# Prologue schedule of the projection-bias path: bias matmuls issued apart from the ScalarE copy and DMA that turn the row into columns

A Trainium2 kernel in raw Bass, reviewed for correctness before it was run.

## The reference

~~~python
import numpy as np
import jax
import jax.numpy as jnp
def _softmax(x, axis=-1):
    return jax.nn.softmax(x, axis=axis)
def _gelu(x):
    return jax.nn.gelu(x, approximate=True)
def _silu(x):
    return jax.nn.silu(x)
def _sigmoid(x):
    return jax.nn.sigmoid(x)
def _layernorm(x, axis=-1, eps=1e-05):
    m = jnp.mean(x, axis=axis, keepdims=True)
    v = jnp.var(x, axis=axis, keepdims=True)
    return (x - m) / jnp.sqrt(v + eps)
def _scatter_add(tgt, idx, src, axis=0):
    return tgt.at[idx].add(src)
def _segment_sum(src, seg, n):
    return jax.ops.segment_sum(src, seg, n)
kernel_name = 'mk_xattn_seq_d1_seqx_r2_432b35'
def setup_inputs(seed: int=0):
    np.random.seed(seed)
    _w = jnp.asarray
    def _rec_inputs():
        import jax
        import jax.numpy as jnp
        _rk = jax.random.key(seed)
        x = -0.0005207 + 1.001 * jax.random.normal(jax.random.fold_in(_rk, 1), (16, 256, 512), jnp.float32)
        _lenS = 256 - jax.random.randint(jax.random.fold_in(_rk, 7), (16,), 0, max(1, 256 // 4) + 1, jnp.int32)
        _lenS2 = 256 - jax.random.randint(jax.random.fold_in(_rk, 8), (16,), 0, max(1, 256 // 4) + 1, jnp.int32)
        _ctx_1024P = jax.random.normal(jax.random.fold_in(_rk, 11), (16, 16, 512), jnp.float32)
        _ctx_1024c = jax.random.dirichlet(jax.random.fold_in(_rk, 511), 0.3 * jnp.ones((16,), jnp.float32), (16, 256))
        _ctx_1024t = jnp.einsum('bsk,bkd->bsd', _ctx_1024c, _ctx_1024P)
        _ctx_1024t = _ctx_1024t * jax.lax.rsqrt(jnp.mean(jnp.square(_ctx_1024t)) + 1e-12) * 0.953939
        ctx_1024 = 4.13588e-05 + 0.999923 * (_ctx_1024t + 0.3 * jax.random.normal(jax.random.fold_in(_rk, 611), (16, 256, 512), jnp.float32))
        fside_BxSx2_0 = jax.random.uniform(jax.random.fold_in(_rk, 13), (16, 256, 2), jnp.float32, 0.0, 0.999707)
        fside_BxS2x2_0 = jax.random.uniform(jax.random.fold_in(_rk, 14), (16, 256, 2), jnp.float32, 0.0, 0.999884)
        _validS = jnp.arange(256)[None, :] < _lenS[:, None]
        _validS2 = jnp.arange(256)[None, :] < _lenS2[:, None]
        _causal = jnp.tril(jnp.ones((256, 256), dtype=bool))
        mask_BxS2_bf1 = jnp.ones((16, 256), dtype=bool)
        return (x, ctx_1024, fside_BxSx2_0, fside_BxS2x2_0, mask_BxS2_bf1)
    x, ctx_1024, fside_BxSx2_0, fside_BxS2x2_0, mask_BxS2_bf1 = _rec_inputs()
    def _L0_xattn_setup():
        import jax, jax.numpy as jnp
        import numpy as np
        LN_EPS = 1e-05
        def _ln(x, g, b):
            mu = jnp.mean(x, axis=-1, keepdims=True)
            var = jnp.var(x, axis=-1, keepdims=True)
            return (x - mu) * jax.lax.rsqrt(var + LN_EPS) * g + b
        key = jax.random.key(seed)
        ks = jax.random.split(key, 16)
        B, L, T, D, H = (4, 256, 1024, 512, 16)
        Dh = D * 4
        s = 0.02
        return {'queries': jax.random.normal(ks[0], (B, L, D), jnp.float32), 'tokens': jax.random.normal(ks[1], (B, T, D), jnp.float32), 'token_mask': jnp.ones((B, T), jnp.bool_), 'query_coords': jax.random.uniform(ks[2], (B, L, 2), jnp.float32), 'token_coords': jax.random.uniform(ks[3], (B, T, 2), jnp.float32), 'q_norm_g': jnp.ones((D,), jnp.float32), 'q_norm_b': jnp.zeros((D,), jnp.float32), 'kv_norm_g': jnp.ones((D,), jnp.float32), 'kv_norm_b': jnp.zeros((D,), jnp.float32), 'in_proj_w': jax.random.normal(ks[4], (3 * D, D), jnp.float32) * s, 'in_proj_b': jnp.zeros((3 * D,), jnp.float32), 'out_proj_w': jax.random.normal(ks[5], (D, D), jnp.float32) * s, 'out_proj_b': jnp.zeros((D,), jnp.float32), 'spatial_scale': jnp.ones((H,), jnp.float32), 'spatial_offset': jnp.zeros((H,), jnp.float32), 'mlp_norm_g': jnp.ones((D,), jnp.float32), 'mlp_norm_b': jnp.zeros((D,), jnp.float32), 'mlp_w1': jax.random.normal(ks[6], (Dh, D), jnp.float32) * s, 'mlp_b1': jnp.zeros((Dh,), jnp.float32), 'mlp_w2': jax.random.normal(ks[7], (D, Dh), jnp.float32) * s, 'mlp_b2': jnp.zeros((D,), jnp.float32)}
    _L0_xattn_all = _L0_xattn_setup()
    _L0_xattn_in = {k: v for k, v in _L0_xattn_all.items() if k in ('q_norm_g', 'q_norm_b', 'kv_norm_g', 'kv_norm_b', 'in_proj_w', 'in_proj_b', 'out_proj_w', 'out_proj_b', 'spatial_scale', 'spatial_offset', 'mlp_norm_g', 'mlp_norm_b', 'mlp_w1', 'mlp_b1', 'mlp_w2', 'mlp_b2')}
    del _L0_xattn_all
    return {'x': x, 'ctx_1024': ctx_1024, 'fside_BxSx2_0': fside_BxSx2_0, 'fside_BxS2x2_0': fside_BxS2x2_0, 'mask_BxS2_bf1': mask_BxS2_bf1, 'L0_xattn_q_norm_g': _L0_xattn_in['q_norm_g'], 'L0_xattn_q_norm_b': _L0_xattn_in['q_norm_b'], 'L0_xattn_kv_norm_g': _L0_xattn_in['kv_norm_g'], 'L0_xattn_kv_norm_b': _L0_xattn_in['kv_norm_b'], 'L0_xattn_in_proj_w': _L0_xattn_in['in_proj_w'], 'L0_xattn_in_proj_b': _L0_xattn_in['in_proj_b'], 'L0_xattn_out_proj_w': _L0_xattn_in['out_proj_w'], 'L0_xattn_out_proj_b': _L0_xattn_in['out_proj_b'], 'L0_xattn_spatial_scale': _L0_xattn_in['spatial_scale'], 'L0_xattn_spatial_offset': _L0_xattn_in['spatial_offset'], 'L0_xattn_mlp_norm_g': _L0_xattn_in['mlp_norm_g'], 'L0_xattn_mlp_norm_b': _L0_xattn_in['mlp_norm_b'], 'L0_xattn_mlp_w1': _L0_xattn_in['mlp_w1'], 'L0_xattn_mlp_b1': _L0_xattn_in['mlp_b1'], 'L0_xattn_mlp_w2': _L0_xattn_in['mlp_w2'], 'L0_xattn_mlp_b2': _L0_xattn_in['mlp_b2']}
def reference(x, ctx_1024, fside_BxSx2_0, fside_BxS2x2_0, mask_BxS2_bf1, L0_xattn_q_norm_g, L0_xattn_q_norm_b, L0_xattn_kv_norm_g, L0_xattn_kv_norm_b, L0_xattn_in_proj_w, L0_xattn_in_proj_b, L0_xattn_out_proj_w, L0_xattn_out_proj_b, L0_xattn_spatial_scale, L0_xattn_spatial_offset, L0_xattn_mlp_norm_g, L0_xattn_mlp_norm_b, L0_xattn_mlp_w1, L0_xattn_mlp_b1, L0_xattn_mlp_w2, L0_xattn_mlp_b2):
    import jax
    import jax.numpy as jnp
    def _L0_xattn_ref(queries, tokens, token_mask, query_coords, token_coords, q_norm_g, q_norm_b, kv_norm_g, kv_norm_b, in_proj_w, in_proj_b, out_proj_w, out_proj_b, spatial_scale, spatial_offset, mlp_norm_g, mlp_norm_b, mlp_w1, mlp_b1, mlp_w2, mlp_b2):
        import jax, jax.numpy as jnp
        import numpy as np
        LN_EPS = 1e-05
        def _ln(x, g, b):
            mu = jnp.mean(x, axis=-1, keepdims=True)
            var = jnp.var(x, axis=-1, keepdims=True)
            return (x - mu) * jax.lax.rsqrt(var + LN_EPS) * g + b
        B, L, D = queries.shape
        T = tokens.shape[1]
        H = spatial_scale.shape[0]
        hd = D // H
        q = _ln(queries, q_norm_g, q_norm_b)
        kv = _ln(tokens, kv_norm_g, kv_norm_b)
        qp = q @ in_proj_w[:D].T + in_proj_b[:D]
        kp = kv @ in_proj_w[D:2 * D].T + in_proj_b[D:2 * D]
        vp = kv @ in_proj_w[2 * D:].T + in_proj_b[2 * D:]
        qh = qp.reshape(B, L, H, hd).transpose(0, 2, 1, 3)
        kh = kp.reshape(B, T, H, hd).transpose(0, 2, 1, 3)
        vh = vp.reshape(B, T, H, hd).transpose(0, 2, 1, 3)
        scores = jnp.einsum('bhld,bhtd->bhlt', qh, kh) / np.sqrt(hd).astype(np.float32)
        diff = query_coords[:, :, None, :] - token_coords[:, None, :, :]
        dist = jnp.sqrt(jnp.maximum(jnp.sum(diff * diff, axis=-1), 0.0))
        bias = -spatial_scale[None, :, None, None] * dist[:, None] + spatial_offset[None, :, None, None]
        scores = scores + bias
        key_padding = ~token_mask
        scores = jnp.where(key_padding[:, None, None, :], -jnp.inf, scores)
        attn = jax.nn.softmax(scores, axis=-1)
        attn_out = jnp.einsum('bhlt,bhtd->bhld', attn, vh)
        attn_out = attn_out.transpose(0, 2, 1, 3).reshape(B, L, D)
        attn_out = attn_out @ out_proj_w.T + out_proj_b
        x = queries + attn_out
        h = _ln(x, mlp_norm_g, mlp_norm_b)
        h = jax.nn.gelu(h @ mlp_w1.T + mlp_b1, approximate=False)
        x = x + (h @ mlp_w2.T + mlp_b2)
        return x
    x = _L0_xattn_ref(x, ctx_1024, mask_BxS2_bf1, fside_BxSx2_0, fside_BxS2x2_0, L0_xattn_q_norm_g, L0_xattn_q_norm_b, L0_xattn_kv_norm_g, L0_xattn_kv_norm_b, L0_xattn_in_proj_w, L0_xattn_in_proj_b, L0_xattn_out_proj_w, L0_xattn_out_proj_b, L0_xattn_spatial_scale, L0_xattn_spatial_offset, L0_xattn_mlp_norm_g, L0_xattn_mlp_norm_b, L0_xattn_mlp_w1, L0_xattn_mlp_b1, L0_xattn_mlp_w2, L0_xattn_mlp_b2)
    return x
_drawn_inputs = setup_inputs
def setup_inputs(seed=0):
    import zlib
    import numpy as np
    out = dict(_drawn_inputs(seed))
    spreads = {'L0_xattn_q_norm_g': (1.0, 0.6),
     'L0_xattn_q_norm_b': (0.0, 2.0),
     'L0_xattn_kv_norm_g': (1.0, 0.6),
     'L0_xattn_kv_norm_b': (0.0, 0.42),
     'L0_xattn_in_proj_b': (0.0, 0.1),
     'L0_xattn_out_proj_b': (0.0, 0.1),
     'L0_xattn_spatial_scale': (1.0, 0.6),
     'L0_xattn_spatial_offset': (0.0, 2.0),
     'L0_xattn_mlp_norm_g': (1.0, 0.2),
     'L0_xattn_mlp_norm_b': (0.0, 0.348),
     'L0_xattn_mlp_b1': (0.0, 0.1),
     'L0_xattn_mlp_b2': (0.0, 0.1)}
    factors = {'fside_BxSx2_0': 8.0, 'fside_BxS2x2_0': 8.0}
    for name, (base, spread) in spreads.items():
        noise = np.random.default_rng([zlib.crc32(name.encode()), seed]).standard_normal(out[name].shape)
        drawn = base * np.exp(spread * noise) if base else spread * noise
        out[name] = jnp.asarray(drawn.astype(out[name].dtype))
    for name, factor in factors.items():
        out[name] = (out[name] * factor).astype(out[name].dtype)
    return out
~~~

## The kernel before

This version passed the check below.

Parts that the change does not touch are left out, as marked.

~~~python
from contextlib import ExitStack
import concourse.bass as bass
from concourse import mybir
F32 = mybir.dt.float32
F32R = mybir.dt.float32r
BF16 = mybir.dt.bfloat16
F16 = mybir.dt.float16
U8 = mybir.dt.uint8
ALU = mybir.AluOpType
ACT = mybir.ActivationFunctionType
P = 128
LN_EPS = 1e-05
P_SCALE = 2.0 ** 14
HI, LO = 0, 1
PASSES = ((HI, HI), (HI, LO), (LO, HI))
PV_PASSES = ((0, 0), (0, 1), (0, 2), (1, 0), (1, 1))
class Signal:
    def __init__(self, sem, step=1):
        self.sem, self.step, self.count = sem, step, 0
class Queue:
    def __init__(self):
        self.ops, self.seen = [], {}
# ... lines 23 to 40 left out
def build_block(nc, x, ctx, tok_xy, q_xy, mask, w_qkv, w_o, w_1, w_2, cols, b_o, b_2, sp_scale, sp_offset, out, x1_dram):
    B, L, D = x.shape
    T = ctx.shape[1]
    H = sp_scale.shape[1]
    HD = D // H
    FF = w_1.shape[1]
    KT = D // P
    LC, TC = L // P, T // P
    HG, HPG = H // 4, 4
    MT = FF // P
    N_ITEMS = B * H
    GROUP_TOK = 512
    N_GROUPS = B * L // GROUP_TOK
    GT = GROUP_TOK // P
    SCORE_SCALE = float(HD) ** -0.5
    assert (L, T, D, HD, KT, HG) == (256, 256, 512, 32, 4, 4)
    es = ExitStack()
    with es:
        ARENA, ARENA_END = 16512, 229344
# ... lines 60 to 83 left out
        SOFT_RING, PT_RING, STACK_RING = 7, 6, 3
# ... lines 85 to 99 left out
        dist = sb("dist", [P, 2, LC, T], F32)
        attnT = sb("attnT", [P, 2, 2, HG, L], F32R)
        w_o_sb = sb("w_o_sb", [P, 2, KT, D], F32R)
        mask_u8 = sb("mask_u8", [P, T], U8)
        mask_row = sb("mask_row", [P, 2, T], F32)
        w_stage = [sb(f"w_stage{i}", [P, KT, D], F32, off) for i, off in enumerate((at["attnT"], at["attnT"] + KT * D * 4, at["pT"]))]
        bias_row = sb("bias_row", [P, 3, D], F32, at["v_parts"] + TC * 3 * D * 2)
        bias_w = sb("bias_w", [P, 3 * KT], F32)
        CHUNKS, CHUNK = MT // 4, 4
        chunk_bytes = 2 * KT * CHUNK * P * 4
        w_1_sb = [sb(f"w_1_{c}", [P, 2, KT, CHUNK * P], F32R, at["w_qkv_sb"] + c * chunk_bytes) for c in range(CHUNKS)]
        w_2_at = (at["stack"] + chunk_bytes // 2, at["soft"], at["soft"] + chunk_bytes, at["w_o_sb"])
        w_2_sb = [sb(f"w_2_{c}", [P, 2, CHUNK, D], F32R, off) for c, off in enumerate(w_2_at)]
        w_1_raw = [sb(f"w_1_raw{c}", [P, KT, CHUNK * P], F32, at[f"w_1_{c}"] + chunk_bytes // 2) for c in range(CHUNKS)]
        w_2_raw = [sb(f"w_2_raw{c}", [P, CHUNK, D], F32, off + chunk_bytes // 2) for c, off in enumerate(w_2_at)]
        hT = [sb(f"hT{g}", [P, 2, KT, GROUP_TOK], F32R, off)
              for g, off in enumerate((at["w_qkv_sb"] + CHUNKS * chunk_bytes, at["attnT"]))]
        x1_g = [sb(f"x1_g{g}", [P, GT, D], F32, off) for g, off in enumerate((at["raw"], at["soft"] + 2 * chunk_bytes))]
        x1_n = sb("x1_n", [P, 2, D], F32, at["tok_rows"])
        b_2_sb = sb("b_2", [P, D], F32, at["x1_g1"] + GT * D * 4)
        hid_bytes = 2 * GROUP_TOK * 4
        hid = [sb(f"hid{i}", [P, 2, GROUP_TOK], F32R, off)
               for i, off in enumerate((at["stack"], at["stack"] + hid_bytes, at["qk_parts"]))]
        gelu = sb("gelu", [P, 2, GROUP_TOK], F32, at["qk_parts"] + hid_bytes)
        assert at["w_1_0"] + CHUNKS * chunk_bytes + 2 * KT * GROUP_TOK * 4 <= at["raw"] and at["b_2"] + D * 4 <= at["attnT"]
        assert at["w_2_0"] + chunk_bytes <= at["qk_parts"] and at["gelu"] + 2 * GROUP_TOK * 4 <= at["soft"]
        def bank(name):
            return es.enter_context(nc.psum_tensor(name, [P, 512], F32))
        ps_s = [bank("ps_s0"), bank("ps_s1")]
        ps_pt = [bank("ps_pt0"), bank("ps_pt1")]
        ps_pv = bank("ps_pv")
        ps_tr = bank("ps_tr")
        ps_qk = bank("ps_qk")
        ps_vo = bank("ps_vo")
        def sig(name, step=1):
            return Signal(es.enter_context(nc.semaphore(name)), step)
        def dsig(name):
            return sig(name, 16)
        pe, act, dve, pool, sp = Queue(), Queue(), Queue(), Queue(), Queue()
        s_cols, s_small, s_bo = dsig("s_cols"), dsig("s_small"), dsig("s_bo")
        cols_in = sp.do(lambda e: e.dma_start(cols_sb[:], cols), s_cols)
        G_Q, B_Q, G_KV, B_KV, B_IN, G_M, B_M, B_1 = 0, 4, 8, 12, 16, 28, 32, 36
        s_id, s_cst = sig("s_id"), sig("s_cst")
        SMALL = ((scale_neg[:], sp_scale.to_broadcast([P, H])), (offset_sb[:], sp_offset.to_broadcast([P, H])), (q_neg[:], q_xy))
        pool.wait(pool.do(lambda e: e.memset(ident[:], 0.0), s_id))
        ident_done = pool.do(lambda e: e.affine_select(out=ident[:], in_=ident[:], compare_op=ALU.not_equal, fill=1.0,
                                                       base=0, pattern=[[-1, P]], channel_multiplier=1), s_id)
        pool.wait(ident_done)
        ones_done = pool.do(lambda e: e.memset(stack[96:97, :, :, 0, :].bitcast(F32), 1.0), s_id)
        pool.wait(ones_done)
        half_done = pool.do(lambda e: e.memset(neg_half[:], -0.5), s_id)
        dve.wait(cols_in)
        gq_done = dve.do(lambda e: e.tensor_scalar(gq[:], cols_sb[:, G_Q:G_Q + KT], SCORE_SCALE, None, ALU.mult), s_cst)
        s_raw = [dsig(f"s_raw{i}") for i in range(4)]
        s_st, s_ag, s_ve, s_rs, s_ap = sig("s_st"), sig("s_ag"), sig("s_ve"), sig("s_rs"), sig("s_ap")
        s_xtr, s_xhi, s_xlo = sig("s_xtr"), sig("s_xhi"), sig("s_xlo")
        s_qk, s_qkhi, s_qklo = sig("s_qk"), sig("s_qkhi"), sig("s_qklo")
        s_stack = [dsig(f"s_stack{i}") for i in range(4)]
        s_v, s_va, s_vr, s_vb, s_vc = [sig(n) for n in ("s_v", "s_va", "s_vr", "s_vb", "s_vc")]
        s_xy, s_sq, s_d2, s_dist = dsig("s_xy"), sig("s_sq"), sig("s_d2"), sig("s_dist")
        s_mu, s_mrow = dsig("s_mu"), sig("s_mrow")
        s_bias, s_score, s_max, s_exp, s_inv, s_norm = [sig(n) for n in ("s_bias", "s_score", "s_max", "s_exp", "s_inv", "s_norm")]
        s_t, s_pthi, s_ptlo, s_pv, s_y, s_ahi, s_alo = [sig(n) for n in ("s_t", "s_pthi", "s_ptlo", "s_pv", "s_y", "s_ahi", "s_alo")]
        s_o, s_res, s_x1 = sig("s_o"), dsig("s_res"), sig("s_x1")
        s_x1st = dsig("s_x1st")
        done = {}
        FIRST_USE = ("xlo_last", "qklo_last", "vo_free", "vc_last", "x1st_last", "gy_last")
        def got(*key):
            if key not in done and (key[0] in FIRST_USE or any(i < 0 for i in key[1:])):
                return None
            return done[key]
        CTX, X = 1, 0
        x_rows = x.rearrange("b (c p) d -> (b c) p d", p=P)
        c_rows = ctx.rearrange("b (c p) d -> (b c) p d", p=P)
        SEC_Q, SEC_K, SEC_V, SEC_O = range(4)
        STAGE = {SEC_Q: 1, SEC_K: 0, SEC_V: 2, SEC_O: 0}
        s_w = [dsig(f"s_w{sec}") for sec in range(4)]
        s_w_hi, s_w_lo = sig("s_w_hi"), sig("s_w_lo")
        s_brow, s_brow_sb, s_bcol_in, s_bcol = sig("s_brow"), sig("s_brow_sb"), dsig("s_bcol_in"), sig("s_bcol")
        ps_brow = {SEC_Q: ps_s[0], SEC_K: ps_s[1], SEC_V: ps_pt[0]}
        def small_load():
            for dst, src in SMALL:
                done["small_in",] = sp.do(lambda e, d=dst, s=src: e.dma_start(d, s), s_small)
            done["bo",] = sp.do(lambda e: e.dma_start(b_o_sb[:], b_o.to_broadcast([P, D])), s_bo)
        def small_negate():
            dve.wait(got("small_in"))
            dve.do(lambda e: e.tensor_scalar(scale_neg[:], scale_neg[:], -1.0, None, ALU.mult), s_cst)
            done["small",] = dve.do(lambda e: e.tensor_scalar(q_neg[:], q_neg[:], -1.0, None, ALU.mult), s_cst)
        def weight_load(sec):
            src = w_o if sec == SEC_O else w_qkv[:, sec * D:(sec + 1) * D]
            sp.wait(*(got("wlo", SEC_K), got("brow", SEC_K)) if sec == SEC_O else ())
            done["win", sec] = sp.do(lambda e: e.dma_start(w_stage[STAGE[sec]][:], src.rearrange("(k p) n -> p k n", p=P)), s_w[sec])
        def weight_bias(sec):
            pe.wait(got("win", sec), cols_in)
            b_ln = B_Q if sec == SEC_Q else B_KV
            for k in range(KT):
                mm = lambda e, k=k: e.matmul(
                    ps_brow[sec][0:1, :], cols_sb[:, b_ln + k:b_ln + k + 1],
                    w_stage[STAGE[sec]][:, k, :].rearrange("p (m q) -> p q m", m=KT), start=(k == 0), stop=(k == KT - 1))
                done["brow", sec] = pe.do(mm, s_brow if k == KT - 1 else None)
            act.wait(got("brow", sec))
            row = bias_row[0:1, sec, :]
            copied = act.do(lambda e: e.activation(row, ps_brow[sec][0:1, :], ACT.Copy), s_brow_sb)
            sp.wait(copied)
            done["bcol_in", sec] = sp.do(lambda e: e.dma_start(bias_w[:, sec * KT:(sec + 1) * KT], row), s_bcol_in)
        def bias_column(sec):
            part = slice(sec * KT, (sec + 1) * KT)
            dve.wait(got("bcol_in", sec))
            r = dve.do(lambda e: e.tensor_tensor(bias_qkv[:, part], bias_w[:, part], cols_sb[:, B_IN + sec * KT:B_IN + (sec + 1) * KT], ALU.add), s_bcol)
            if sec == SEC_Q:
                dve.wait(r)
                r = dve.do(lambda e: e.tensor_scalar(bias_qkv[:, part], bias_qkv[:, part], SCORE_SCALE, None, ALU.mult), s_bcol)
            done["bcol", sec] = r
        def weight_split(sec, k):
            raw_w = w_stage[STAGE[sec]][:, k, :]
            hi, lo = [w_o_sb[:, part, k, :] if sec == SEC_O else w_qkv_sb[:, part, k, sec * D:(sec + 1) * D] for part in (HI, LO)]
            g = {SEC_Q: gq[:, k:k + 1], SEC_O: 1.0}.get(sec, cols_sb[:, G_KV + k:G_KV + k + 1])
            act.wait(got("win", sec), gq_done)
            hi_done = act.do(lambda e: e.activation(hi, raw_w, ACT.Copy, scale=g), s_w_hi)
            dve.wait(hi_done)
            done["wlo", sec] = dve.do(lambda e: e.scalar_tensor_tensor(
                out=lo, in0=raw_w, scalar=g, in1=hi.bitcast(F32), op0=ALU.mult, op1=ALU.subtract), s_w_lo)
        def load_tile(b, i):
            src = (x_rows if i < 2 else c_rows)[b * 2 + i % 2]
            sp.wait(got("xtr", b - 1, i))
            done["raw", b, i] = sp.do(lambda e: e.dma_start(raw[:, i, :], src), s_raw[i])
        def load_geometry(b):
            sp.wait(got("sq", b - 1))
            done["xy", b] = sp.do(lambda e, b=b: e.dma_start(
                tok_rows[:], tok_xy[b:b + 1].to_broadcast([P, 2, T])), s_xy)
            sp.wait(got("mrow_conv", b - 1))
            done["mask", b] = sp.do(lambda e, b=b: e.dma_start(mask_u8[96:97, :], mask[b:b + 1, :]), s_mu)
        def norm_stats(b, i):
            dve.wait(got("raw", b, i), got("ap", b - 1, i), got("rstd", b - 1, i // 2))
            st = dve.do(lambda e: e.bn_stats(stats[:, i, :], raw[:, i, :]), s_st)
            dve.wait(st)
            done["ag", b, i] = dve.do(lambda e: e.bn_aggr(mean_var[:, i, :], stats[:, i, :]), s_ag)
        def norm_eps(b, which):
            pair = slice(2 * which, 2 * which + 2)
            dve.wait(got("ag", b, 2 * which + 1), got("rstd", b - 1, which))
            done["ve", b, which] = dve.do(lambda e: e.tensor_scalar(
                var_eps[:, pair], mean_var[:, pair, 1], LN_EPS, None, ALU.add), s_ve)
        def norm_rstd(b, which):
            pair = slice(2 * which, 2 * which + 2)
            pool.wait(got("ve", b, which), half_done, got("ap", b - 1, 2 * which + 1))
            done["rstd", b, which] = pool.do(lambda e: e.tensor_tensor(rstd[:, pair], var_eps[:, pair], neg_half[:, pair], ALU.pow), s_rs)
        def norm_apply(b, i):
            dve.wait(got("rstd", b, i // 2))
            done["ap", b, i] = dve.do(lambda e: e.tensor_scalar(
                raw[:, i, :], raw[:, i, :], mean_var[:, i, 0:1], rstd[:, i:i + 1], ALU.subtract, ALU.mult), s_ap)
        def x_transpose(b, i):
            pe.wait(got("ap", b, i), got("xlo_last"), ident_done)
            for k in range(KT):
                tr = lambda e, i=i, k=k: e.transpose(ps_tr[:, k * P:(k + 1) * P], raw[:, i, k * P:(k + 1) * P], ident[:])
                last = pe.do(tr, s_xtr if k == KT - 1 else None)
            done["xtr", b, i] = last
        def x_parts(b, i):
            ring, which, tok = b % 2, i // 2, (i % 2) * P
            src = ps_tr[:].rearrange("p (k t) -> p k t", k=KT)
            hi = xT[:, ring, which, HI, :, tok:tok + P]
            lo = xT[:, ring, which, LO, :, tok:tok + P]
            act.wait(got("xtr", b, i), got("qk", 4 * (b - 2) + 3, 1), got("vproj", b - 2, 1))
            hi_done = act.do(lambda e, o=hi, s=src: e.activation(o, s, ACT.Copy), s_xhi)
            dve.wait(hi_done)
            done["xlo", b, i] = done["xlo_last",] = dve.do(lambda e, o=lo, s=src, h=hi: e.tensor_tensor(
                o, s, h.bitcast(F32), ALU.subtract), s_xlo)
        def qk_steps(G, which):
            b, hg = divmod(G, HG)
            ring = b % 2
            steps = []
            for k in range(KT):
                for wp, xp in PASSES:
                    first, last = (k, wp, xp) == (0, 0, 0), (k, wp, xp) == (KT - 1,) + PASSES[-1]
                    col = which * D + hg * P
                    mm = lambda e, k=k, wp=wp, xp=xp, f=first, l=last, c=col: e.matmul(
                        ps_qk[:, which * L:(which + 1) * L], w_qkv_sb[:, wp, k, c:c + P], xT[:, ring, which, xp, k, :], start=f, stop=l)
                    def step(mm=mm, f=first, l=last):
                        if f:
                            pe.wait(got("xlo", b, 2 * which + 1), got("qklo_last"), got("wlo", SEC_Q), got("wlo", SEC_K))
                        r = pe.do(mm, s_qk if l else None)
                        if l:
                            done["qk", G, which] = r
                    steps.append(step)
            return steps
        def qk_split(G):
            src, col, hi_of, lo_of = [], [], [], []
            for which in range(2):
                src.append(ps_qk[:, which * L:(which + 1) * L])
                col.append(bias_qkv[:, which * KT + G % HG:which * KT + G % HG + 1])
                his = slice(0, 2) if which else slice(1, 3)
                hi_of.append(qk_parts[:, his, which, :])
                lo_of.append(qk_parts[:, 2 if which else 0, which, :])
            act.wait(got("qk", G, 1), got("stack", G - 1), got("bcol", SEC_Q), got("bcol", SEC_K))
            for which in range(2):
                twice = src[which].rearrange("p (o l) -> p o l", o=1).to_broadcast([P, 2, L])
                hi_done = act.do(lambda e, o=hi_of[which], i=twice, c=col[which]: e.activation(o, i, ACT.Identity, bias=c), s_qkhi)
            dve.wait(hi_done)
            for which in range(2):
                done["qklo", G] = done["qklo_last",] = dve.do(
                    lambda e, o=lo_of[which], i=src[which], h=qk_parts[:, 1, which, :], c=col[which]: e.scalar_tensor_tensor(
                        out=o, in0=i, scalar=c, in1=h.bitcast(F32), op0=ALU.add, op1=ALU.subtract), s_qklo)
# ... lines 301 to 317 left out
        def v_steps(b, tt):
            ring = b % 2
            steps = []
            for k in range(KT):
                for xp, wp in PASSES:
# ... lines 323 to 325 left out
                    def step(mm=mm, f=first, l=last):
                        if f:
                            pe.wait(got("xlo", b, 3), got("vo_free"), got("wlo", SEC_V))
                        r = pe.do(mm, s_v if l else None)
                        if l:
                            done["vproj", b, tt] = r
                    steps.append(step)
            return steps
        def v_split(b, tt):
            first = v_parts[:, b % 2, tt, 0, :]
            act.wait(got("vproj", b, tt), got("pv", 4 * (b - 2) + 3), got("bcol_in", SEC_V) if b == 1 else None)
            va = act.do(lambda e: e.activation(first, ps_vo[:], ACT.Copy), s_va)
            dve.wait(va, got("vc_last"))
# ... lines 339 to 356 left out
        def dist_floor(b):
            dve.wait(got("d2", b))
            d = dist[:, b % 2, :, :]
            done["d2max", b] = dve.do(lambda e: e.tensor_scalar(d, d, 0.0, None, ALU.max), s_d2)
        def dist_sqrt(b):
            d = dist[:, b % 2, :, :]
# ... lines 363 to 369 left out
        def scores(i):
            b, h = divmod(i, H)
            ring, j = (i // 4) % STACK_RING, i % 4
            pe.wait(got("stack", i // 4), got("max", i - 2))
            for lc in range(LC):
                mm = lambda e, lc=lc: e.matmul(ps_s[i % 2][:, lc * T:(lc + 1) * T], stack[0:97, ring, j, 0, lc * P:(lc + 1) * P],
                                               stack[0:97, ring, j, 1, :], start=True, stop=True)
                r = pe.do(mm, s_score if lc == LC - 1 else None)
            done["score", i] = r
        def score_max(i):
            dve.wait(got("score", i), got("bias", i), got("exp", i - SOFT_RING))
            for lc in range(LC):
                done["max", i] = done["max", i, lc] = dve.do(lambda e, lc=lc: e.tensor_tensor_reduce(
                    soft[:, i % SOFT_RING, lc, :], ps_s[i % 2][:, lc * T:(lc + 1) * T], soft[:, i % SOFT_RING, lc, :], -1.0, 3.0e38,
                    ALU.add, ALU.min, neg_max[:, i % SOFT_RING, lc:lc + 1]), s_max)
        def exps(i):
            act.wait(got("inv", i - SOFT_RING))
            for lc in range(LC):
                act.wait(got("max", i, lc))
                done["exp", i] = act.do(lambda e, lc=lc: e.activation(
                    soft[:, i % SOFT_RING, lc, :], soft[:, i % SOFT_RING, lc, :], ACT.Exp, scale=-1.0, bias=neg_max[:, i % SOFT_RING, lc:lc + 1],
# ... lines 391 to 399 left out
        def p_transpose(i):
            pe.wait(got("norm", i), got("ptlo", i - 2))
            for tc in range(TC):
                for lc in range(LC):
                    tr = lambda e, tc=tc, lc=lc: e.transpose(
                        ps_pt[i % 2][:, tc * L + lc * P:tc * L + (lc + 1) * P], soft[:, i % SOFT_RING, lc, tc * P:(tc + 1) * P], ident[:])
                    r = pe.do(tr, s_t if (tc, lc) == (TC - 1, LC - 1) else None)
            done["t", i] = r
        def p_parts(i):
            hi, lo = pT[:, i % PT_RING, 0, :], pT[:, i % PT_RING, 1, :]
            act.wait(got("t", i), got("pv", (i - PT_RING) // 4) if i >= PT_RING else None)
            hi_done = act.do(lambda e: e.activation(hi, ps_pt[i % 2][:], ACT.Copy), s_pthi)
            dve.wait(hi_done)
            done["ptlo", i] = dve.do(lambda e: e.tensor_tensor(lo, ps_pt[i % 2][:], hi, ALU.subtract), s_ptlo)
        ROUNDS = [(tc, pp, vp) for tc in range(TC) for pp, vp in PV_PASSES]
        def attend(G):
            b, hg = divmod(G, HG)
            pe.wait(got("ptlo", 4 * G + 3), got("v", b, 1), got("y", G - 1))
            for n, (tc, pp, vp) in enumerate(ROUNDS):
                for j in range(HPG):
                    h = hg * HPG + j
                    mm = lambda e, tc=tc, pp=pp, vp=vp, j=j, h=h, n=n: e.matmul(
                        ps_pv[32 * j:32 * j + 32, 0:L], v_parts[:, b % 2, tc, vp, h * HD:(h + 1) * HD],
                        pT[:, (4 * G + j) % PT_RING, pp, tc * L:(tc + 1) * L], start=(n == 0), stop=(n == len(ROUNDS) - 1))
                    r = pe.do(mm, s_pv if (n, j) == (len(ROUNDS) - 1, HPG - 1) else None)
            done["pv", G] = r
        def attn_scale(G):
            hg = G % HG
            dve.wait(got("pv", G), got("alo", G - 1), got("bcol", SEC_V))
            done["y", G] = dve.do(lambda e: e.tensor_scalar(
                attn_y[:], ps_pv[:, 0:L], 1.0 / P_SCALE, bias_qkv[:, 2 * KT + hg:2 * KT + hg + 1], ALU.mult, ALU.add), s_y)
# ... lines 431 to 439 left out
        def o_steps(b, tt):
            steps = []
            for k in range(KT):
                for ap_, wp in PASSES:
# ... lines 444 to 446 left out
                    def step(mm=mm, f=first, l=last):
                        if f:
                            pe.wait(got("alo", 4 * b + 3), got("vo_free"), got("wlo", SEC_O))
                        r = pe.do(mm, s_o if l else None)
                        if l:
                            done["oproj", b, tt] = r
# ... lines 453 to 472 left out
        LAST_G, LAST_B, LAST_I = B * HG - 1, B - 1, B * H - 1
# ... lines 474 to 502 left out
        def g_load(g):
            for i in range(GT):
                sp.wait(*[got("x1st", 2 * g + 1, tt) for tt in range(2)], got("gst", g - 2, i),
                        *(got("xtr", LAST_B, n) for n in range(4)) if g == 0 else (got("pv", LAST_G), got("bias", LAST_I)))
                done["gin", g, i] = sp.do(lambda e, i=i: e.dma_start(x1_g[g % 2][:, i, :], x1_dram[g * GT + i]), s_g[g % 2 * 4 + i])
        def g_bias(g, i):
# ... lines 509 to 522 left out
        def g_apply(g, i):
            prev = (g, i - 2) if i >= 2 else (g - 1, i + 2)
            dve.wait(got("grs", g), got("glo", *prev), got("sq", LAST_B), got("d2", LAST_B))
            done["gap", g, i] = dve.do(lambda e: e.tensor_scalar(
                x1_n[:, i % 2, :], x1_g[g % 2][:, i, :], mean_var[:, i, 0:1], rstd[:, i:i + 1], ALU.subtract, ALU.mult), s_gap)
        def g_transpose(g, i):
            bank = ps_tr if g == 0 else ps_pv
            pe.wait(got("gap", g, i), got("gy_last"), got("xlo_last"), got("y", LAST_G) if g else None)
            for k in range(KT):
                tr = lambda e, k=k: e.transpose(bank[:, k * P:(k + 1) * P], x1_n[:, i % 2, k * P:(k + 1) * P], ident[:])
                done["gtr", g, i] = pe.do(tr, s_gtr if k == KT - 1 else None)
        def g_affine(g, i):
            bank = ps_tr if g == 0 else ps_pv
            dve.wait(got("gtr", g, i))
            for k in range(KT):
# ... lines 538 to 540 left out
        def g_parts(g, i):
            src = x1_n[:, i % 2, :].rearrange("p (k t) -> p k t", k=KT)
            hi, lo = [hT[g % 2][:, part, :, i * P:(i + 1) * P] for part in (HI, LO)]
            act.wait(got("gy", g, i), got("m1", (g - 2) * MT + MT - 1),
                     *((got("qk", LAST_G, 1), got("vproj", LAST_B, 1)) if g == 0 else (got("oproj", LAST_B, 1),)))
            hi_done = act.do(lambda e: e.activation(hi, src, ACT.Copy), s_ghi)
            pool.wait(hi_done)
# ... lines 548 to 552 left out
        def mlp_up(s):
            g, m = divmod(s, MT)
            pe.wait(got("glo", g, GT - 1), got("w1lo", m // CHUNK), got("gelu", s - 2), got("qklo_last"), got("gy", 0, GT - 1))
            for k in range(KT):
                for wp, xp in PASSES:
                    first, last = (k, wp, xp) == (0, 0, 0), (k, wp, xp) == (KT - 1,) + PASSES[-1]
                    mm = lambda e, k=k, wp=wp, xp=xp, f=first, l=last: e.matmul(
                        ps_m1[s % 2][:], w_1_sb[m // CHUNK][:, wp, k, m % CHUNK * P:(m % CHUNK + 1) * P],
                        hT[g % 2][:, xp, k, :], start=f, stop=l)
                    done["m1", s] = pe.do(mm, s_m1 if last else None)
        def mlp_gelu(s):
            m = s % MT
# ... lines 565 to 572 left out
        def mlp_down(s):
            g, m = divmod(s, MT)
            pe.wait(got("hlo", s), got("w2lo", m), got("max", LAST_I), got("ptlo", LAST_I))
            for i in range(GT):
                if m == 0:
                    pe.wait(got("out", g - 1, i))
                for hp, wp in PASSES:
                    mm = lambda e, i=i, hp=hp, wp=wp: e.matmul(
                        ps_acc[i][:], hid[s % 3][:, hp, i * P:(i + 1) * P], w_2_sb[m // CHUNK][:, wp, m % CHUNK, :],
                        start=(m == 0 and (hp, wp) == PASSES[0]), stop=(m == MT - 1 and (hp, wp) == PASSES[-1]))
                    done["m2", s] = pe.do(mm, s_m2 if (hp, wp) == PASSES[-1] else None)
                if m == MT - 1:
                    tile = x1_g[g % 2][:, i, :]
# ... lines 586 to 599 left out
            if g == 1 and m == 0:
                w2_split(MT - 1)
            if 8 <= m < 12:
                g_bias2(g, m - 8)
            if g + 1 < N_GROUPS:
                if m == 4:
                    g_load(g + 1)
                if m in (6, 7):
                    g_bias(g + 1, 2 * (m - 6))
                    g_bias(g + 1, 2 * (m - 6) + 1)
                if m in (7, 8):
                    g_stats(g + 1, 2 * (m - 7))
                    g_stats(g + 1, 2 * (m - 7) + 1)
                if m == 9:
                    g_eps(g + 1)
                    g_rstd(g + 1)
                if m == 10:
                    g_apply(g + 1, 0)
                    g_apply(g + 1, 1)
                if 12 <= m < 14:
                    g_apply(g + 1, m - 10)
                if 11 <= m < 15:
                    g_transpose(g + 1, m - 11)
                    g_affine(g + 1, m - 11)
                    g_parts(g + 1, m - 11)
        def mlp_step(q):
            s, second = divmod(q, 2)
            if second:
                if 0 <= s - 2:
                    mlp_down(s - 2)
            elif s < N_GROUPS * MT:
                mlp_up(s)
                mlp_gelu(s)
                mlp_side(s)
        fill_vo, fill_qk = [], []
        ITEM, GROUP, BATCH = 1, HPG, H
        def v_fill(b, tt):
            fill_vo.extend(v_steps(b, tt))
        def fill(queue, n):
            for step in queue[:n]:
                step()
            del queue[:n]
        TILES = (2, 3, 0, 1)
        def tiles(first, step):
            return [(BATCH, first + 4 * n, lambda b, i=i: step(b, i)) for n, i in enumerate(TILES)]
        def halves(first, step, apart=4):
            return [(BATCH, first + apart * n, lambda b, n=n: step(b, n)) for n in range(2)]
        def v_halves(first, step):
            return [(BATCH, first + 4 * n, lambda b, n=n: step(b, n) if b else None) for n in range(2)]
        schedule = [
            (ITEM, -1, scores),
            (ITEM, 0, score_max),
            (ITEM, 2, inverse),
            (ITEM, 5, p_parts),
            (GROUP, -7, qk_split),
            (GROUP, -7, stack_copies),
            *v_halves(-10, v_split),
            *halves(30, add_residual),
            *tiles(-25, x_parts),
            (GROUP, 11, attn_scale),
            (ITEM, 1, exps),
            *v_halves(-9, v_second),
            (GROUP, 12, attn_hi),
            *tiles(-36, norm_stats),
            (BATCH, -31, lambda b: norm_eps(b, CTX)),
            (BATCH, -30, lambda b: norm_rstd(b, CTX)),
            (BATCH, -23, lambda b: norm_eps(b, X)),
            (BATCH, -22, lambda b: norm_rstd(b, X)),
            *tiles(-28, norm_apply),
            *halves(-12, dist_square),
            (BATCH, -10, mask_steps),
            (BATCH, -6, dist_sum),
            (BATCH, -4, dist_floor),
            (BATCH, -2, dist_sqrt),
            (ITEM, 3, normalise),
            (ITEM, -1, bias_tile),
            *v_halves(-8, v_third),
            (GROUP, 12, attn_lo),
            (ITEM, 4, p_transpose),
            (GROUP, 9, attend),
            (GROUP, -10, lambda G: fill_qk.extend(qk_steps(G, 0) + qk_steps(G, 1))),
            *v_halves(-13, v_fill),
            *halves(27, lambda b, tt: fill_vo.extend(o_steps(b, tt))),
            *tiles(-26, x_transpose),
            *tiles(-41, load_tile),
            (BATCH, -17, load_geometry),
            (BATCH, 20, lambda b: load_residual(b, 0)),
            (BATCH, 30, lambda b: load_residual(b, 1)),
        ]
        QK_FILL, VO_FILL = (6, 0, 12, 6), (5, 2, 0, 5)
        single = {}
        def once(slot, step, *args):
            single.setdefault(slot, []).append((step, args))
        FIRST_SLOT = -41
        once(-29, weight_load, SEC_K)
        once(-28, weight_load, SEC_Q)
        once(-28, small_load)
        once(-19, weight_load, SEC_V)
        once(-12, weight_load, SEC_O)
        once(-16, small_negate)
        for slot, sec in ((-14, SEC_K), (-13, SEC_Q), (1, SEC_V)):
            once(slot, weight_bias, sec)
            once(-8 if slot < 0 else slot + 6, bias_column, sec)
        for k in range(KT):
            once(-24 + k, weight_split, SEC_K, k)
            once(-20 + k, weight_split, SEC_Q, k)
            once(-9 + k, weight_split, SEC_V, k)
            once(-4 + k, weight_split, SEC_O, k)
        for tt in range(TC):
            for slot, step in ((-5, v_fill), (-2, v_split), (-1, v_second), (0, v_third)):
                once(slot + 4 * tt, step, 0, tt)
        once(N_ITEMS - 28, g_load, 0)
        for i in range(GT):
            once(N_ITEMS - 24 + i, g_bias, 0, i)
            once(N_ITEMS - 23 + i, g_stats, 0, i)
        once(N_ITEMS - 19, g_eps, 0)
        once(N_ITEMS - 18, g_rstd, 0)
        for i in range(GT):
            once(N_ITEMS + (-17, -16, -9, -7)[i], g_apply, 0, i)
            once(N_ITEMS - 12 + 2 * i, g_transpose, 0, i)
            once(N_ITEMS - 11 + 2 * i, g_affine, 0, i)
            once(N_ITEMS - 10 + 2 * i, g_parts, 0, i)
        for c in range(CHUNKS):
            once(N_ITEMS - 11 + 2 * c, w1_load, c)
        for k in range(KT):
            for c in range(2):
                once(N_ITEMS - 7 + KT * c + k, w1_hi, c, k)
                once(N_ITEMS - 6 + KT * c + k, w1_lo, c, k)
        once(N_ITEMS - 4, w2_load, 0)
        for m in range(CHUNK):
            once(N_ITEMS + 1 + m, w2_split, m)
        once(N_ITEMS - 2, mlp_up, 0)
        once(N_ITEMS - 1, mlp_up, 1)
        once(N_ITEMS + 2, mlp_gelu, 0)
        once(N_ITEMS + 2, mlp_gelu, 1)
        once(N_ITEMS + 3, mlp_up, 2)
        once(N_ITEMS + 3, mlp_gelu, 2)
        once(N_ITEMS + 6, w2_load, 1)
        once(N_ITEMS + 6, w2_load, 2)
        once(N_ITEMS + 6, b2_load)
        once(N_ITEMS + 18, w2_load, 3)
        FIRST_MLP_SLOT, FIRST_MLP_STEP = 5, 5
        LAST_SLOT = N_ITEMS - H + 35
        for slot in range(FIRST_SLOT, LAST_SLOT):
            for every, first, step in schedule:
                k, rest = divmod(slot - first, every)
                if rest == 0 and 0 <= k < N_ITEMS // every:
                    step(k)
            for step, args in single.get(slot, ()):
                step(*args)
            fill(fill_qk, QK_FILL[slot % HPG])
            fill(fill_vo, VO_FILL[slot % HPG])
            if slot >= N_ITEMS + FIRST_MLP_SLOT:
                mlp_step(FIRST_MLP_STEP + slot - N_ITEMS - FIRST_MLP_SLOT)
        for q in range(FIRST_MLP_STEP + LAST_SLOT - N_ITEMS - FIRST_MLP_SLOT, 2 * (N_GROUPS * MT + 2)):
            mlp_step(q)
        for i in range(GT):
            for g in (N_GROUPS - 2, N_GROUPS - 1):
                sp.wait(got("gst", g, i))
        block = es.enter_context(nc.Block())
        block.sync(lambda e: sp.run(e))
        block.scalar(lambda e: act.run(e))
        block.vector(lambda e: dve.run(e))
        block.gpsimd(lambda e: pool.run(e))
        block.tensor(lambda e: pe.run(e))
def kernel(**inputs):
    import numpy as np
    import concourse.bacc as bacc
    from concourse.bass_utils import run_bass_kernel_spmd
    a = {k.replace("L0_xattn_", ""): np.asarray(v) for k, v in inputs.items()}
    x = a["x"]
    B, L, D = x.shape
    def columns(v):
        return v.reshape(-1, P).T
    lay = {
        "x": x,
        "ctx": a["ctx_1024"],
        "tok_xy": a["fside_BxS2x2_0"].transpose(0, 2, 1),
        "q_xy": a["fside_BxSx2_0"].reshape(-1, P, 2).transpose(1, 0, 2).reshape(P, -1),
        "mask": a["mask_BxS2_bf1"].view(np.uint8),
        "w_qkv": a["in_proj_w"].T,
        "w_o": a["out_proj_w"].T,
        "w_1": a["mlp_w1"].T,
        "w_2": a["mlp_w2"].T,
        "cols": np.concatenate([columns(a[n]) for n in (
            "q_norm_g", "q_norm_b", "kv_norm_g", "kv_norm_b", "in_proj_b", "mlp_norm_g", "mlp_norm_b", "mlp_b1")], axis=1),
        "b_o": a["out_proj_b"].reshape(1, -1),
        "b_2": a["mlp_b2"].reshape(1, -1),
        "sp_scale": a["spatial_scale"].reshape(1, -1),
        "sp_offset": a["spatial_offset"].reshape(1, -1),
    }
    nc = bacc.Bacc("TRN2", target_bir_lowering=False, num_devices=1)
    arrays, aps = {}, []
    for name, v in lay.items():
        arrays[f"in_{name}"] = np.ascontiguousarray(v)
        aps.append(nc.dram_tensor(f"in_{name}", v.shape, mybir.dt.from_np(v.dtype), kind="ExternalInput").ap())
    out = nc.dram_tensor("out_0", x.shape, F32, kind="ExternalOutput").ap()
    x1 = nc.dram_tensor("x1_scratch", (B * L // P, P, D), F32).ap()
    build_block(nc, *aps, out, x1)
    return run_bass_kernel_spmd(nc, [arrays], core_ids=[0]).results[0]["out_0"]
~~~

## The change

The change separates the tiny matmuls that fold the LayerNorm shift into the K, Q and V projection biases from the ScalarE copy and DMA that turn each result row into per-partition columns. The K matmuls move to slot -22, soon after the K weights arrive, and the Q matmuls to slot -14. The copies and column DMAs for K and Q go together at slot -13, and V's copy goes one slot after its matmuls. TensorE does its share early, and ScalarE and the sync queue are not held waiting for bias rows while the first tiles are prepared.

~~~diff
--- before.py
+++ after.py
@@ -196,8 +196,9 @@
                 mm = lambda e, k=k: e.matmul(
                     ps_brow[sec][0:1, :], cols_sb[:, b_ln + k:b_ln + k + 1],
                     w_stage[STAGE[sec]][:, k, :].rearrange("p (m q) -> p q m", m=KT), start=(k == 0), stop=(k == KT - 1))
                 done["brow", sec] = pe.do(mm, s_brow if k == KT - 1 else None)
+        def bias_to_columns(sec):
             act.wait(got("brow", sec))
             row = bias_row[0:1, sec, :]
             copied = act.do(lambda e: e.activation(row, ps_brow[sec][0:1, :], ACT.Copy), s_brow_sb)
             sp.wait(copied)
@@ -696,11 +697,12 @@
         once(-28, small_load)
         once(-19, weight_load, SEC_V)
         once(-12, weight_load, SEC_O)
         once(-16, small_negate)
-        for slot, sec in ((-14, SEC_K), (-13, SEC_Q), (1, SEC_V)):
+        for slot, sec in ((-22, SEC_K), (-14, SEC_Q), (1, SEC_V)):
             once(slot, weight_bias, sec)
-            once(-8 if slot < 0 else slot + 6, bias_column, sec)
+            once(max(slot + 1, -13), bias_to_columns, sec)
+            once(max(slot + 6, -8), bias_column, sec)
         for k in range(KT):
             once(-24 + k, weight_split, SEC_K, k)
             once(-20 + k, weight_split, SEC_Q, k)
             once(-9 + k, weight_split, SEC_V, k)
~~~

## The check

The check is the build for the chip, then a run in the instruction-level simulator with its race detector on. The run must end, and the outputs must be finite and agree with the reference within bounds. The ways it can end:

A. it passes
B. a data race: two accesses to the same memory (SBUF, PSUM or DRAM) that nothing orders, a PSUM bank conflict among them
C. a semaphore race: a wait that different increments can meet, or an increment or clear that is not ordered with a wait and can change what the wait sees
D. deadlock or hang: instructions wait on each other for ever, whether the build finds the cycle, the simulator stops, or the run times out
E. NaN or inf turns up in an output or on the way
F. wrong values: finite, but they differ from the reference by more than the check allows
G. a read of memory that was never written or still holds another tile's data, or an access out of bounds
H. the build refuses the kernel: no space, an operand or instruction that the hardware rules do not allow, or a check of the builder such as low-precision accumulation
I. the chip stops the program with an error

## The review, before the run

**Slots.** `once(max(slot + 1, -13), ...)` puts `bias_to_columns` at -13 for K, -13 for Q and 2 for V. `max(slot + 6, -8)` leaves `bias_column` at -8, -8 and 7, as before. K precedes Q within the slot.

Each key is set before it is read:
- `win` K is set at -29 and Q at -28, for PE at -22 and -14.
- `brow` K is set at -22 and Q at -14, for -13. V is set at 1, for 2.
- `got("brow", SEC_K)` in the SEC_O load at -12 finds the value set at -22.

Every wait names an operation already emitted, so emission order is a valid execution order. No cycle can form.

**Counts.**
- `s_brow` is 1, 2, 3 for K, Q, V, in PE order.
- `s_brow_sb` is 1, 2, 3, in ACT order.
- `s_bcol_in` is 16, 32, 48. `v_split` for b == 1 waits for 48 at slot 6, which covers all three reads of `bias_row` before v_parts ring 1 is written.

**PSUM rows held longer.** K's row now stays in `ps_s[1]` from -22 to -13. In the code shown, the next user is `scores(1)` at slot 0. It follows the `got("stack", 0)` wait that `scores(0)` made. Those copies must follow `qk_split(0)` at -7, whose ACT work is queued after the copies at -13. PE also waits `qklo_last` before group 1's projections. `ps_s[0]` for Q is covered the same way. Each row is a closed start/stop group in its own bank.

**V's row in `ps_pt[0]`.** This is the tightest reuse, because the ACT read moved from slot 1 to 2 and `p_transpose(0)` overwrites the bank at 4 with no direct wait on the copy.
- In slot 2 the bias loop registers `bias_to_columns` before the `tt` loop registers `v_split(0, 1)`, so ACT runs the copy before `va`.
- DVE executes `dve.wait(va, ...)` in slot 2, then `score_max(3)` in slot 3.
- PE's `scores(5)` in slot 4 waits `got("max", i - 2)`, which is max 3, and stands before `p_transpose(0)` in the schedule.

The copy is therefore ordered before the overwrite.

**Stage buffers.**
- Stage 0 is overwritten by the SEC_O load, which waits `wlo` K and `brow` K, so all K readers are finished.
- Stage 1 becomes attnT data only after `attn_scale`, long after PE's slot -14.
- Stage 2 becomes pT at slot 5, behind `t(0)`, which follows PE's slot 1 reads.

**Lost transitive order.** SP no longer waits for K's copy at -14. The only SP work shown before the -13 singles is `load_tile(1, 1)`, which waits `xtr(0, 1)` itself. Between the old and new V positions no SP operation is shown: stack copies fall at 1 and 5, and `load_tile(2, 1)` at 3. ACT's delayed wait on V's row skips only `exps(1)`, which has its own `max` waits.

**Least trust.** K's and Q's column DMAs share `s_bcol_in`, and DVE waits for 16 and then 32. With the ACT copies back to back, both DMAs are more likely to be in flight together. The DMA page of the Trainium skill warns that two in-flight DMAs on one semaphore can fill each other's counts, so a wait for 16 is not strictly proof of K's data on the chip.

However, the earlier version had the same pair on the same SP queue, the same counts and the same waits. Nothing there made Q's DMA follow K's completion either, and it passed the detector. The ordering graph is unchanged here; only the timing is closer, as far as the waits on `s_bcol_in` show. With equal sizes and K issued first, the simulator should finish K first.

**Shapes and numerics.** Operands, views and dtypes are untouched. The lambdas capture `sec` and `row` from their own function calls, so deferred execution sees the right section. The same values reach `bias_qkv`.

Chances: A 0.84, B 0.04, C 0.06, D 0.02, E 0.005, F 0.015, G 0.01, H 0.005, I 0.005.

Forecast: A

## The result

The version failed with a semaphore race.

~~~text
SemaphoreRace: DVE (I-4659) waits for semaphore $160 s_bcol_in >= 16, which can be met by SP (I-138) (incremented it to 16) and also by SP (I-140) (incremented it to 32): on hardware the wait may pass after either.
~~~

## The repair

A later version passed the same check. Against the failing version:

~~~diff
--- before.py
+++ after.py
@@ -169,19 +169,20 @@
                 return None
             return done[key]
         CTX, X = 1, 0
         x_rows = x.rearrange("b (c p) d -> (b c) p d", p=P)
         c_rows = ctx.rearrange("b (c p) d -> (b c) p d", p=P)
         SEC_Q, SEC_K, SEC_V, SEC_O = range(4)
         STAGE = {SEC_Q: 1, SEC_K: 0, SEC_V: 2, SEC_O: 0}
         s_w = [dsig(f"s_w{sec}") for sec in range(4)]
         s_w_hi, s_w_lo = sig("s_w_hi"), sig("s_w_lo")
-        s_brow, s_brow_sb, s_bcol_in, s_bcol = sig("s_brow"), sig("s_brow_sb"), dsig("s_bcol_in"), sig("s_bcol")
+        s_brow, s_brow_sb, s_bcol = sig("s_brow"), sig("s_brow_sb"), sig("s_bcol")
+        s_bcol_in = [dsig(f"s_bcol_in{sec}") for sec in range(3)]
         ps_brow = {SEC_Q: ps_s[0], SEC_K: ps_s[1], SEC_V: ps_pt[0]}
         def small_load():
             for dst, src in SMALL:
                 done["small_in",] = sp.do(lambda e, d=dst, s=src: e.dma_start(d, s), s_small)
             done["bo",] = sp.do(lambda e: e.dma_start(b_o_sb[:], b_o.to_broadcast([P, D])), s_bo)
         def small_negate():
             dve.wait(got("small_in"))
             dve.do(lambda e: e.tensor_scalar(scale_neg[:], scale_neg[:], -1.0, None, ALU.mult), s_cst)
             done["small",] = dve.do(lambda e: e.tensor_scalar(q_neg[:], q_neg[:], -1.0, None, ALU.mult), s_cst)
@@ -196,19 +197,19 @@
                 mm = lambda e, k=k: e.matmul(
                     ps_brow[sec][0:1, :], cols_sb[:, b_ln + k:b_ln + k + 1],
                     w_stage[STAGE[sec]][:, k, :].rearrange("p (m q) -> p q m", m=KT), start=(k == 0), stop=(k == KT - 1))
                 done["brow", sec] = pe.do(mm, s_brow if k == KT - 1 else None)
         def bias_to_columns(sec):
             act.wait(got("brow", sec))
             row = bias_row[0:1, sec, :]
             copied = act.do(lambda e: e.activation(row, ps_brow[sec][0:1, :], ACT.Copy), s_brow_sb)
             sp.wait(copied)
-            done["bcol_in", sec] = sp.do(lambda e: e.dma_start(bias_w[:, sec * KT:(sec + 1) * KT], row), s_bcol_in)
+            done["bcol_in", sec] = sp.do(lambda e: e.dma_start(bias_w[:, sec * KT:(sec + 1) * KT], row), s_bcol_in[sec])
         def bias_column(sec):
             part = slice(sec * KT, (sec + 1) * KT)
             dve.wait(got("bcol_in", sec))
             r = dve.do(lambda e: e.tensor_tensor(bias_qkv[:, part], bias_w[:, part], cols_sb[:, B_IN + sec * KT:B_IN + (sec + 1) * KT], ALU.add), s_bcol)
             if sec == SEC_Q:
                 dve.wait(r)
                 r = dve.do(lambda e: e.tensor_scalar(bias_qkv[:, part], bias_qkv[:, part], SCORE_SCALE, None, ALU.mult), s_bcol)
             done["bcol", sec] = r
         def weight_split(sec, k):
~~~

## Why

**What raced.** The message names `s_bcol_in`, one semaphore shared by the column DMAs of K, Q and V. They are issued in that order on the sync queue, so it goes to 16, 32 and 48. The increment to 16 is K's DMA and the one to 32 is Q's. The DVE wait for 16 is the `dve.wait(got("bcol_in", sec))` of `bias_column(SEC_K)`, because only K's `done` value is 16.

That wait is meant to prove that K's columns of `bias_w` have landed. It proves this only if Q's DMA cannot raise the semaphore before K's has finished. `sp.wait(copied)` orders each DMA behind its own ScalarE copy. No SP line shown waits on `s_bcol_in` between the two DMAs. Either increment can therefore supply the 16, which is what the tool says.

**What the change did.** `max(slot + 1, -13)` puts `bias_to_columns` for K (-22) and for Q (-14) in the same slot, -13.

Both matmul groups are issued before that slot, so in program order only ScalarE's wait for Q's row and its second copy lie between the two DMA issues. SP runs wait, DMA, wait, DMA.

In the earlier version K was done in slot -14 and Q in slot -13. These stood between the DMAs:
- Q's four 512-column matmuls on TensorE;
- `x_parts(0, 1)` on ScalarE;
- `load_tile(1, 1)` on SP, whose only live wait is `got("xtr", 0, 1)`.

None of these waits for K's DMA. The shown code thus had no ordering from K's completion to Q's issue before the change either, yet that version passed. A likely reading is that the old issue order mattered: K's DMA stood ahead of `load_tile(1, 1)` on SP, and DVE waits for that load in `norm_stats(1, 1)` before `bias_column(SEC_K)`. The evidence does not settle this: the checker's rule and the simulated times are not shown, and the body of `Queue` is left out.

V's increment to 48 is not in the message, and the code explains why. V's copy on ScalarE follows `qk_split(0)`. That step waits for `got("bcol", SEC_Q), got("bcol", SEC_K)`, which DVE produces after its waits for 16 and 32. V's DMA is therefore ordered behind both.

**The repair.** `s_bcol_in = [dsig(f"s_bcol_in{sec}") for sec in range(3)]` and the use of `s_bcol_in[sec]` in the DMA remove the fault. Each semaphore now receives one DMA's 16 and nothing else, so a wait for 16 can be met only by that section's data. This is a cure, since the wait now means what the reader needs.

The edited `s_brow, s_brow_sb, s_bcol` line only drops the old name. The new slots are not undone, so having both DMAs in slot -13 was acceptable once they stopped sharing a counter. The `v_split` wait for V's DMA now covers V's read of `bias_row` alone. The K and Q reads stay covered through `bcol` and `qk_split`.

A smaller alternative, not run, is to make DVE wait for Q's value, 32, before it reads either part, since 32 needs both DMAs complete.

## On a chip

It can do harm. The DMA page of the Trainium skill says a DMA's engines finish independently and that two DMAs in flight on one semaphore can fill each other's counts, so DVE could add the K part of `bias_w` before all of it has landed and give wrong K biases. By the reference, a finite K bias adds the same amount to all of a query's scores, which the softmax cancels, so the output is damaged mainly when the stale bytes are NaN, inf or large enough to cost precision. No chip run is shown, and the DVE read comes five slots after the DMAs, so the window may seldom be hit.

## The review in hindsight

The review found the exact place under "Least trust": two DMAs on `s_bcol_in`, a wait for 16 and then one for 32, and the skill's warning about shared counts. It gave C only 0.06.

The step that went wrong was to take comfort from "The ordering graph is unchanged here; only the timing is closer", backed by "it passed the detector". It took the order as unchanged without checking the SP queue: K's DMA stood ahead of `load_tile(1, 1)` before and stands behind it now. The same paragraph says that nothing made Q's DMA follow K's completion. That left the hazard open, not closed.

"With equal sizes and K issued first, the simulator should finish K first" argues about likely times, while the question is which increments can meet the wait.

The code could have shown that the wait for 16 is ambiguous; why this version was reported and the old one was not likely lies in the order on SP. Both `bias_to_columns` calls land on -13, with no SP wait on `s_bcol_in` between the DMAs. In the old slots, `load_tile(1, 1)` stood in that gap, behind K's DMA on SP, and DVE waits for it before `bias_column(SEC_K)`.

## What to carry to other kernels

When DMAs share a semaphore and a reader waits for an intermediate count, find the line that makes the later DMA wait for the earlier one's completion, or an earlier wait of the reader that already shows the earlier one complete; issue order on one queue is not such a line. Repeat this check whenever a schedule change moves one of two such DMAs in its queue, because an earlier pass does not prove that they were ordered. One semaphore per DMA that may be in flight keeps one DMA's increments from meeting another DMA's wait.
